# A change to a kernel

A Trainium2 kernel in Tile. Each change is traced through the code before it is run; then its result is given, and at the end why.

## The inputs

From the reference program:

~~~python
kernel_name = 'mk_conv_preact_d1_conv_nchw256_8b64b0'
def setup_inputs(seed: int = 0):
    np.random.seed(seed)
    _w = jnp.asarray
    def _rec_inputs():
        import jax
        import jax.numpy as jnp
        _gk = jax.random.key(seed)
        x = 7.22e-05 + 1 * jax.random.normal(jax.random.fold_in(_gk, 1), (32, 256, 32, 32), jnp.float32)
        return x
    x = _rec_inputs()
    def _L0_conv_setup():
        import jax, jax.numpy as jnp
        import numpy as np
        N_HEADS = 8
        EMBED_C = 256
        OUT_C = 256
        MASK_CENTER = True
        def _to_multihead(t):
            B, C, S = t.shape
            return jnp.transpose(t.reshape(B, N_HEADS, C // N_HEADS, S), (0, 1, 3, 2))
        key = jax.random.key(seed)
        ks = jax.random.split(key, 5)
        B, C, H, W = (32, 256, 32, 32)
        x = jax.random.normal(ks[0], (B, C, H, W), dtype=jnp.float32)
        s = 1.0 / np.sqrt(C)
        q_w = jax.random.normal(ks[1], (EMBED_C, C), dtype=jnp.float32) * s
        q_b = jax.random.normal(ks[2], (EMBED_C,), dtype=jnp.float32) * s
        kv_w = jax.random.normal(ks[3], (EMBED_C + OUT_C, C), dtype=jnp.float32) * s
        kv_b = jax.random.normal(ks[4], (EMBED_C + OUT_C,), dtype=jnp.float32) * s
        return {'x': x, 'q_w': q_w, 'q_b': q_b, 'kv_w': kv_w, 'kv_b': kv_b}
    _L0_conv_all = _L0_conv_setup()
    _L0_conv_in = {k: v for k, v in _L0_conv_all.items() if k in ('q_w', 'q_b', 'kv_w', 'kv_b', )}
    del _L0_conv_all
    return {
        "x": x,
        "L0_conv_q_w": _L0_conv_in["q_w"],
        "L0_conv_q_b": _L0_conv_in["q_b"],
        "L0_conv_kv_w": _L0_conv_in["kv_w"],
        "L0_conv_kv_b": _L0_conv_in["kv_b"],
    }
~~~

## The kernel

This version passes the check below. Parts that the changes do not touch are left out, as marked.

~~~python
import math
from contextlib import ExitStack
import concourse.bass as bass
import concourse.tile as tile
from concourse import mybir
from concourse.masks import make_identity
from concourse._compat import with_exitstack
F32 = mybir.dt.float32
I32 = mybir.dt.int32
AF = mybir.ActivationFunctionType
ALU = mybir.AluOpType
AX = mybir.AxisListType
ENG = mybir.EngineType
PSUM = bass.MemoryType.PSUM
P = 128
HD = 32
CPG = 8
HALF = 512
MASKED = -10000.0
LOWEST = -1.0e30
# ... lines 21 to 23 left out
SHORT = 3 * P
ROW = 64
KEYS = 64
# ... lines 27 to 36 left out
):
    nc = tc.nc
    B, C, H, W = x.shape
    S = H * W
    NG = C // P
    NB = S // P
    NH = S // HALF
    BPH = HALF // P
    SCALE = 1.0 / math.sqrt(HD)
    const = ctx.enter_context(tc.tile_pool(name="const", bufs=1))
# ... lines 47 to 54 left out
    pick = const.tile([P, HD], F32, name="pick")
# ... lines 56 to 58 left out
    nc.gpsimd.affine_select(
        out=avg, in_=avg, pattern=[[-CPG, P // CPG], [0, CPG]],
        compare_op=ALU.is_ge, fill=0.0, base=0, channel_multiplier=1,
    )
    nc.gpsimd.affine_select(
        out=avg, in_=avg, pattern=[[CPG, P // CPG], [0, CPG]],
        compare_op=ALU.is_ge, fill=0.0, base=CPG - 1, channel_multiplier=-1,
# ... lines 66 to 69 left out
    inv_last = const.tile([P, 4, HALF // HD], F32, name="inv_last")
    place = const.tile([P, 1], mybir.dt.uint32, name="place")
    nc.gpsimd.iota(place, pattern=[[0, 1]], base=0, channel_multiplier=1)
# ... lines 73 to 76 left out
    wT = const.tile([P, NG, 3 * C], F32, name="wT")
    qk_bias = const.tile([P, 2, NG], F32, name="qk_bias")
    v_bias_col = const.tile([P, NG], F32, name="v_bias_col")
    def unshifted():
        live = {}
# ... lines 82 to 84 left out
        xpool = tc.alloc_tile_pool(name="xpool", bufs=4)
        def load_part(b, g, cols):
            if (g, cols.start) == (0, 0):
                live["x", b] = xpool.tile([P, NG, S], F32, tag="x", name=f"x_{b}")
            nc.sync.dma_start(out=live["x", b][:, g, cols], in_=x_in[b, :, g, cols])
        def load(b):
            width = S if b else HALF
            for g in range(NG):
                for at in range(0, S, width):
                    load_part(b, g, slice(at, at + width))
        load(0)
        work = tc.alloc_tile_pool(name="work", bufs=2)
        qkpool = tc.alloc_tile_pool(name="qkpool", bufs=2)
        epool = tc.alloc_tile_pool(name="epool", bufs=3)
        small = tc.alloc_tile_pool(name="small", bufs=2)
        dram = tc.alloc_tile_pool(name="dram", bufs=2, space=bass.MemoryType.DRAM)
        ps_s = tc.alloc_tile_pool(name="ps_s", bufs=2, space=PSUM)
        ps_t = tc.alloc_tile_pool(name="ps_t", bufs=1, space=PSUM)
        ps_o = tc.alloc_tile_pool(name="ps_o", bufs=1, space=PSUM)
        pools = [xpool, work, qkpool, epool, small, dram, ps_s, ps_t, ps_o]
        def lone(name):
            return ps_o.tile([P, HALF], F32, tag="acc", name=name)
        def room(name):
            at = live.pop("room", None)
            if at is None:
                at = ps_s.tile([P, 2, HALF], F32, tag="sT", name=name)
                live["room"] = at
                return at[:, 0, :]
            return at[:, 1, :]
        def load_weights(junk):
# ... lines 115 to 118 left out
            for n, w in enumerate((q_w, kv_w[0:C], kv_w[C : 2 * C])):
                live["wn", n] = epool.tile([P, 4, SHORT], F32, tag=f"eh{n}", bufs=1, name=f"wn_{n}")[:, :NG, :C]
                nc.sync.dma_start(out=live["wn", n], in_=w.rearrange("(o p) c -> p o c", p=P))
            nc.sync.dma_start(out=qk_bias[:, 0, :], in_=q_b.rearrange("(g p) -> p g", p=P))
            nc.sync.dma_start(out=qk_bias[:, 1, :], in_=kv_b[0:C].rearrange("(g p) -> p g", p=P))
            nc.sync.dma_start(out=v_bias_col, in_=kv_b[C : 2 * C].rearrange("(g p) -> p g", p=P))
        def turn_weights(n):
            wn = live["wn", n]
            pt = ps_s.tile([P, 2, HALF], F32, tag="sT", name=f"wt_{n}")
            for cc in range(NG):
                for o in range(NG):
                    nc.tensor.transpose(pt[:, cc, o * P : (o + 1) * P], wn[:, o, cc * P : (cc + 1) * P], ident)
            nc.scalar.copy(wT[:, :, n * C : (n + 1) * C], pt[:, :, :C])
        def keep_busy(n, width=P):
# ... lines 133 to 147 stand in the diff
        def norm_channels(b, g):
            if g == 0:
                live["mv", b] = small.tile([P, NG, 2], F32, tag="mv", name=f"mv_{b}")
                live["st", b] = small.tile([P, NG, NH * 6], F32, tag="st", bufs=1, name=f"st_{b}")
            st = live["st", b][:, g, :].rearrange("p (c s) -> p c s", c=NH)
            def one(c):
                nc.vector.bn_stats(st[:, c, :], live["x", b][:, g, c * HALF : (c + 1) * HALF])
            steps = [lambda c=c: one(c) for c in range(NH)]
            if b == 0:
                steps.append(lambda: nc.vector.bn_aggr(live["mv", b][:, g, :], st))
            return steps
# ... lines 159 to 170 left out
        def norm_groups(b):
# ... lines 172 to 174 left out
            return [lambda g=g: nc.vector.bn_aggr(mv[:, g, :], live["eight", b][:, :, g, :]) for g in range(NG)] + [
                lambda: nc.vector.tensor_scalar(mean, mv[:, :, 0], -1.0, None, ALU.mult),
                lambda: nc.vector.tensor_scalar(rstd, mv[:, :, 1], 1e-5, None, ALU.add),
            ]
        def norm_mean(b):
            mv = live["mv", b]
            pm = lone(f"pm_{b}")
            product(pm[:, :NG], avg, mv[:, :, 0])
            live["dev", b] = small.tile([P, NG], F32, tag="dev", bufs=1, name=f"dev_{b}")
# ... lines 184 to 191 left out
        def norm_variance(b):
            pv = lone(f"pv_{b}")
            product(pv[:, :NG], avg, live.pop(("dev", b)))
# ... lines 195 to 204 left out
        def norm_apply(b, hf, g, which=(0, 1)):
            if (g, which[0]) == (0, 0):
                live["xn", b, hf] = work.tile([P, NG, HALF], F32, tag="xn", bufs=2, name=f"xn_{b}_{hf}")
            xn, xt = live["xn", b, hf][:, g, :], live["x", b][:, g, hf * HALF : (hf + 1) * HALF]
            rstd = live["rstd", b][:, g : g + 1]
            for s in which:
                to, of = blocks(xn, s), blocks(xt, s, s == 1)
                if (b, hf, s) == (0, 0, 1):
                    nc.scalar.activation(to, live["less_mean"][:, g], AF.Identity, scale=rstd)
                elif b == 0:
                    nc.vector.tensor_scalar(to, of, live["minus_mean", b][:, g : g + 1], rstd, ALU.add, ALU.mult)
                else:
                    nc.scalar.activation(to, of, AF.Identity, bias=live["shift", b][:, g : g + 1], scale=rstd)
        def project_qk(b, g, n, hf, bank=room):
            key = ("qk"[n], b, g)
            if hf == 0:
                live[key] = qkpool.tile([P, S], F32, tag="qk"[n], name=f"{'qk'[n]}_{b}_{g}")
# ... lines 222 to 231 stand in the diff
            if (g, n, hf) == (1, 1, 0):
                nc.scalar.sem_inc(copied, 1)
        def project_v(b, n, bank=room):
# ... lines 235 to 246 stand in the diff
            def qk(n, g, hf, *bank):
                return lambda: project_qk(b, g, n, hf, *bank)
            def v(n, *bank):
# ... lines 250 to 279 stand in the diff
            order, waits = [], 0
            for word in VISITS[i][4].split():
                if word == "W":
                    order.append(waits)
# ... lines 284 to 290 stand in the diff
                if isinstance(op, int) or op[2] is None:
                    continue
                later = [
                    m for m in range(n + 1, len(order))
                    if not isinstance(order[m], int) and order[m][2] == op[2] and order[m][0] != op[0]
                ]
                if later:
                    met = [k for k in order[n : later[0]] if isinstance(k, int)]
                    raised[met[-1], op[:2]] = n
            begin = order.index(0)
            ends = {n: k for (k, _), n in raised.items()}
            for n, k in ends.items():
                order_of = [m for m, x in enumerate(order) if x == k and isinstance(x, int)]
# ... lines 304 to 337 stand in the diff
            banks = [ps_s.tile([P, 2, HALF], F32, tag="sT", name=f"sT_{name}_{a}") for a in range(2)]
            tri = ps_t.tile([P, 3 * HALF], F32, tag="tri", name=f"tri_{name}")
            long_of = {j: banks[a][:, n, :] for a in range(2) for n, j in enumerate(heads[a])}
            first, rest = [], []
            for n, op in enumerate(order):
                if isinstance(op, int):
                    live["free", op] = live.get(("free", op), 0) + list(ends.values()).count(op)
                    wait = nc.tensor.wait_ge(bank_free[op], live["free", op])
                    for ins in first:
                        tc.declare_no_dep(wait.ins, ins.ins, reason="the semaphore orders them")
                    continue
# ... lines 349 to 351 left out
                if op[2] is not None:
                    if n < begin:
                        tc.no_tile_sem_insts.add(ins.ins.name)
                        first.append(ins)
                    else:
                        rest.append(ins)
            for lo in rest:
                for ins in first:
                    tc.declare_no_dep(lo.ins, ins.ins, reason="the semaphore orders them")
            for a in range(2):
                step = heads[a][1] - heads[a][0]
                nc.scalar.activation(e[:, heads[a][0] : heads[a][1] + 1 : step, :], banks[a], AF.Exp)
            if v == N - 3:
                nc.scalar.sem_inc(begun, 1)
            exp = nc.scalar.activation(
                eh[:, :, :wide], tri.rearrange("p (j q) -> p j q", q=SHORT)[:, :, :wide], AF.Exp
            )
            for ins in first:
                tc.add_to_no_dep_group(f"first_{name}", ins.ins)
                tc.add_to_no_dep_group("first", ins.ins)
            tc.declare_no_dep(exp.ins, group=f"first_{name}", reason="through the last products")
            tc.declare_fence(exp.ins, group=f"first_{name}")
            live["e", b, g, "L", i], live["e", b, g, "H", i] = e, eh
            mask(b, g, i)
        def tile_of(b, g, at):
            kind, i, cols = at
            return live["e", b, g, kind, i][:, :, cols]
        def values(b, v, part):
            g, i = divmod(v, len(VISITS))
            hf, *parts = PRODUCTS[i]
            total = sum(map(len, parts))
            for n, (at, kb, of) in enumerate(parts[part], part * len(parts[0])):
                first, last = FIRST[hf] == i and n == 0, LAST[hf] == i and n == total - 1
                if first:
                    live["acc"] = lone(f"acc_{b}_{g}_{hf}")
                acc, e = live["acc"], tile_of(b, g, at)
                for j in range(4):
                    h = 4 * g + j
                    nc.tensor.matmul(
                        acc[HD * j : HD * (j + 1), of], lhsT=live["v", b][:, kb, h * HD : (h + 1) * HD],
                        rhs=e[:, j, :], start=first, stop=last, skip_group_check=True,
                    )
            if part and LAST[hf] == i:
                if (b, g, hf) == (B - 1, NG - 1, NH - 1):
                    live["num", b, NH * g + hf] = acc
                else:
                    num = work.tile([P, HALF], F32, tag="num", bufs=8, name=f"num_{b}_{g}_{hf}")
                    nc.scalar.copy(num, acc)
                    live["num", b, NH * g + hf] = num
        def add_keys(b, v):
            g, i = divmod(v, len(VISITS))
            def one(to, at):
                to = tile_of(b, g, to)
                nc.vector.tensor_add(to, to, tile_of(b, g, at))
            hf = PRODUCTS[i][0]
            if LAST[hf] == i:
                live["sum", b, g, hf] = live["e", b, g, "L", hf]
            return [lambda pair=pair: one(*pair) for pair in ADDS[i]]
        def in_turn(chains):
            chains = [list(c) for c in chains]
            while any(chains):
# ... lines 413 to 415 left out
        def fold(b, n, rows):
            total = live["sum", b, *divmod(n, NH)]
            if (n, rows) == (1, HD):
                nc.gpsimd.drain()
            if (n, rows) == (1, 2 * HD):
                nc.gpsimd.wait_ge(begun, b + 1)
            if (n, rows) == (3, 2 * HD):
                nc.gpsimd.wait_ge(copied, b + 2)
            nc.gpsimd.dma_start(out=total[:rows], in_=total[rows : 2 * rows], accum_op=ALU.add)
        def stack(b, n):
            if n == 0:
                live["folded", b] = work.tile([P, 4, HALF], F32, tag="folded", bufs=1, name=f"folded_{b}")
            total = live.pop(("sum", b, *divmod(n, NH)))
            nc.sync.dma_start(out=live["folded", b][n * HD : (n + 1) * HD], in_=total[:HD])
        def sum_folded(b, heads):
            if heads.start == 0:
                live["rows", b] = small.tile([P, ROW], F32, tag="rows", name=f"rows_{b}")
            def turn(j):
                live["turned", j] = small.tile([P, HALF], F32, tag="turned", name=f"turned_{b}_{j}")
                nc.vector.transpose(live["turned", j], live["folded", b][:, j, :])
            def reduce(j):
                nc.vector.tensor_reduce(
                    live["rows", b][:, j * HALF // HD : (j + 1) * HALF // HD],
                    live.pop(("turned", j)).rearrange("p (k r) -> p k r", r=HD), AX.X, ALU.add,
                )
            return [lambda j=j, f=f: f(j) for f in (turn, reduce) for j in heads]
        def sum_keys(pd, e, of, start=True, stop=True):
            for j in range(4):
                nc.tensor.matmul(
                    pd[HD * j : HD * (j + 1), of], lhsT=pick, rhs=e[:, j, :],
                    start=start, stop=stop, skip_group_check=True,
                )
        def sums(n, parts, more=True):
# ... lines 449 to 451 left out
            for k, (at, of) in enumerate(parts):
                sum_keys(
                    live["pd", n], tile_of(B - 1, n // NH, at), of, start and k == 0, k == len(parts) - 1 and not more
# ... lines 455 to 457 left out
            elif not more:
                live["den", n] = small.tile([P, HALF], F32, tag="den", bufs=2, name=f"den_{n}")
                nc.scalar.copy(live["den", n], live["pd", n])
        def check(b):
            rows = live["rows", b]
            def both():
                nc.vector.scalar_tensor_tensor(in_range, rows, SUM_MIN, in_range, ALU.is_ge, ALU.mult)
                nc.vector.scalar_tensor_tensor(in_range, rows, SUM_MAX, in_range, ALU.is_le, ALU.mult)
            return [both]
        def invert(b, between=lambda: None):
            rows = live["rows", b]
# ... lines 469 to 471 left out
            nc.vector.reciprocal(inv, rows)
# ... lines 473 to 476 left out
            nc.sync.dma_start(
                out=spread.rearrange("a n j (m c) -> (n j m) a c", c=HD), in_=turned.rearrange("p (a c) -> p a c", a=2),
            )
        def with_scores(ahead=0):
            v = live["visit"]
            more = [n for i in range(v + 1, v + 1 + ahead) for n in PROGRAMS[i % len(VISITS)][1].values()]
            nc.sync.wait_ge(bank_free[0], live["free", 0] + more.count(0))
        def spread_inverses(b, h):
            if h == 0:
                live["rb", b] = work.tile([P, 4, HALF], F32, tag="rb", bufs=1, name=f"rb_{b}")
            nc.sync.dma_start(
                out=live["rb", b][h * HD : (h + 1) * HD],
                in_=live["spread", b][h // 2, :, h % 2, :].unsqueeze(0).broadcast_to([HD, 4, HALF]),
            )
        def invert_here(b, n, within=slice(0, HALF)):
            if ("rb", b) not in live:
                live["rb", b] = work.tile([P, 4, HALF], F32, tag="folded", bufs=1, name="rb_last")
            k = (within.stop - within.start) // HD
            turned = small.tile([P, HALF], F32, tag="turned", name=f"turned_{b}_{n}_{within.start}")[:, : k * HD]
            inv = inv_last[:, n, within.start // HD : within.stop // HD]
            return [
                lambda: nc.vector.transpose(turned, live["den", n][:, within]),
                lambda: nc.vector.reciprocal(inv, turned.rearrange("p (k r) -> p k r", r=HD)[:, :, 0]),
                lambda: nc.vector.transpose(
                    live["rb", b][:, n, within].rearrange("p (k r) -> p k r", r=HD),
                    inv.unsqueeze(2).broadcast_to([P, k, HD]),
                ),
            ]
        def finish(b, n, within=slice(0, HALF), later=None, queue=nc.sync):
            g, hf = divmod(n, NH)
# ... lines 507 to 519 stand in the diff
                if later is None:
# ... lines 521 to 530 stand in the diff
            last = inv_last.rearrange("p n k -> p (n k)")
            bounds = [small.tile([P, ROW], F32, tag=tag, name=f"{tag}_last") for tag in ("rows", "inv")]
            nc.gpsimd.tensor_scalar(bounds[0], last, 1.0 / SUM_MAX, None, ALU.is_ge)
            nc.gpsimd.tensor_scalar(bounds[1], last, 1.0 / SUM_MIN, None, ALU.is_le)
            pc = room("pc")
            for n, part in enumerate([in_range] + bounds):
                nc.tensor.matmul(pc[0:1, :ROW], lhsT=ones, rhs=part, start=n == 0, stop=n == 2)
            count = const.tile([1, 1], F32, name="count")
            nc.scalar.activation(pc[0:1, :ROW], pc[0:1, :ROW], AF.Identity, accum_out=count)
            inside = const.tile([1, 1], I32, name="inside")
            nc.scalar.copy(inside, count)
# ... lines 542 to 579 stand in the diff
        FIRST, LAST = (0, 2), (1, 4)
# ... lines 581 to 593 stand in the diff
                (("L", 1, Q(2, 4)), ("D", 3, Q(0, 2))),
# ... lines 595 to 605 stand in the diff
        def when(i, f, where=at):
            where.setdefault(i, []).append(f)
        def prepare(b, whens):
            for n, f in zip(whens, [
                lambda: norm_channels(b, 0), lambda: norm_channels(b, 1), lambda: norm_gather(b), lambda: norm_spread(b),
                lambda: norm_groups(b), lambda: norm_rstd(b),
            ] + [lambda hf=hf, g=g: norm_apply(b, hf, g) for hf, g in ((0, 0), (0, 1), (1, 0))]
              + [lambda s=s: norm_apply(b, 1, 1, (s,)) for s in range(2)]):
                if n is None:
                    in_turn([f() or []])
                elif isinstance(n, tuple):
                    n[1].setdefault(n[0], []).insert(len(beside.get(n[0], ())) if n[1] is beside else 0, f)
                else:
                    when(n, f, after)
        def between():
            for chain in live["chains"]:
# ... lines 622 to 629 stand in the diff
        SPREAD = (1, 1, 3, 4)
        FINISH = (N + 11, N + 11, N + 12, N + 13)
        every = range(4)
        ALIGN = 52, 0, 16
        with tc.manual_schedule(engines={ENG.PE, ENG.Activation, ENG.DVE, ENG.Pool, ENG.SP}):
            junk = small.tile([P, 1], F32, tag="most", name="junk")
            nc.scalar.activation(junk, ones, AF.Exp)
            load_weights(junk)
            for _ in range(ALIGN[0]):
                nc.vector.drain()
            for _ in range(ALIGN[1]):
                nc.gpsimd.wait_ge(live["arrived"], 1)
            keep_busy(56, HD)
# ... lines 643 to 645 left out
            keep_busy(6, HD)
            odd = work.tile([P, 4, HALF], F32, tag="folded", bufs=1, name="less_mean")[:, 0, :]
            live["less_mean"] = odd.rearrange("p (g n t) -> p g n t", g=NG, t=P)
            for g in range(NG):
                nc.scalar.activation(
                    live["less_mean"][:, g], blocks(live["x", 0][:, g, :HALF], 1, True), AF.Identity,
# ... lines 652 to 657 left out
            for _ in range(ALIGN[2]):
                nc.sync.drain()
            norm_deviation(0)
            norm_variance(0)
            turn_weights(0)
            norm_rstd(0)
            for hf in range(NH):
                for g in range(NG):
                    norm_apply(0, hf, g)
                if hf == 0:
                    turn_weights(1)
                    keep_busy(1)
# ... lines 670 to 676 stand in the diff
                    when(n, f)
            if B > 1:
                prepare(1, (None, None, None, None, (1, beside), 2, 3, 4, 6, 6, 7))
            for b in range(B):
                first, last = b * N, b == B - 1
                if b >= 1:
                    for n, f in zip(PROJECT, projections(b)):
                        when(first + n, f)
                if b >= 2:
                    for n in range(NG * NH):
                        cols = slice(n % NH * HALF, (n % NH + 1) * HALF)
                        v = max(first - 2 * N + LOAD, 0)
                        if n % NH == 0:
                            when(v, lambda n=n: with_scores(n // NH))
                        when(v, lambda b=b, n=n, cols=cols: load_part(b, n // NH, cols))
                    prepare(b, [
                        (first + n, {5: at}.get(k, beside)) if k in (0, 1, 4, 5) else first + n for k, n in enumerate(PREPARE)
                    ])
                if not last:
                    for n in every:
                        v = first + SUMS[n]
                        when(v, lambda b=b, n=n: fold(b, n, 2 * HD), at if n == 0 else after)
                        when(v + 1, lambda b=b, n=n: fold(b, n, HD), after)
                        when(first + STACK[n], lambda b=b, n=n: stack(b, n), at if n else after)
                    late = b == B - 2
                    v = first + N + (4 if late else 5)
                    when(v, lambda b=b: sum_folded(b, every[:2]), beside)
                    when(v + 1, lambda b=b: sum_folded(b, every[2:]), beside)
# ... lines 705 to 710 left out
                    if not late:
                        when(first + FINISH[0], lambda b=b: check(b), beside)
                    for n in every:
                        v = first + (N + 8 + n // 2 if late else FINISH[n])
                        later = None if late else lambda send, first=first, v=v, n=n: when(*((first + 2 * N + 3, send) if n < 2 else (v + 1, send, after)))
                        when(v, lambda b=b, n=n, later=later: finish(b, n, later=later), beside)
                else:
                    when(first + 4, lambda: sums(0, WHOLE_OF[:1], False), after)
                    when(first + 7, lambda: sums(1, WHOLE_OF[1:2], False))
                    when(first + 8, lambda: sums(2, WHOLE_OF[2:3] + FIRST_ROWS, False))
                    for n, v in enumerate((6, 7, 8)):
                        when(first + v, lambda b=b, n=n: in_turn([invert_here(b, n)]), after)
                        when(first + v, lambda b=b, n=n: in_turn([finish(b, n)]), after)
            for i in range(B * N + 1):
                live["visit"] = i
                live.pop("room", None)
                if i < B * N:
                    scores(*divmod(i, N))
                b, v = divmod(i - 1, N)
                if i == B * N:
                    sums(3, FOURTH, False)
                live["chains"] = [f() for f in beside.pop(i, ())]
                if i:
                    values(b, v, 0)
                for f in at.pop(i, ()):
# ... lines 736 to 740 left out
                if i == B * N - 1:
                    sums(3, WHOLE_OF[3:] + SECOND + THIRD)
                for f in after.pop(i, ()):
                    f()
            assert not at and not after and not beside
# ... lines 746 to 748 left out
        for ins in nc.cur_bb.bb.instructions:
            if "TilePoolBoundary op=release" in ins.concise():
                tc.declare_no_dep(ins, group="first", reason="exponentials behind them are waited for")
        return inside
    def shifted():
        with ExitStack() as inner:
            pool = inner.enter_context(tc.tile_pool(name="g_pool", bufs=1))
            ps = inner.enter_context(tc.tile_pool(name="g_ps", bufs=1, space=PSUM))
            v_bias = pool.tile([P, C], F32, name="v_bias")
            nc.sync.dma_start(out=v_bias, in_=kv_b[C : 2 * C].rearrange("(o c) -> o c", o=1).broadcast_to([P, C]))
# ... lines 759 to 761 left out
            nc.gpsimd.iota(hidden_i, pattern=[[-P, NB]], base=S, channel_multiplier=-1)
# ... lines 763 to 766 left out
            nc.gpsimd.affine_select(
                out=mask, in_=mask, pattern=[[-1, 2 * S]],
                compare_op=ALU.is_gt, fill=LOWEST, base=S, channel_multiplier=1,
# ... lines 770 to 772 left out
            nc.gpsimd.affine_select(
                out=head_rows, in_=head_rows, pattern=[[-HD, 4]],
                compare_op=ALU.is_ge, fill=0.0, base=0, channel_multiplier=1,
            )
            nc.gpsimd.affine_select(
                out=head_rows, in_=head_rows, pattern=[[HD, 4]],
                compare_op=ALU.is_ge, fill=0.0, base=HD - 1, channel_multiplier=-1,
# ... lines 780 to 782 left out
            for j in range(4):
                nc.gpsimd.memset(head_cols[:, j * (P + HD) : j * (P + HD) + HD], 1.0)
            with tc.For_i(0, B, 1) as b:
                xt = pool.tile([P, NG, S], F32, name="g_x")
                nc.sync.dma_start(out=xt, in_=x_in[bass.ds(b, 1)].rearrange("o p g s -> p (o g) s"))
                mv = pool.tile([P, NG, 2], F32, name="g_mv")
                for g in range(NG):
                    st = pool.tile([P, NH, 6], F32, name="g_st")
                    for c in range(NH):
                        nc.vector.bn_stats(st[:, c, :], xt[:, g, c * HALF : (c + 1) * HALF])
                    nc.vector.bn_aggr(mv[:, g, :], st)
                pp = ps.tile([P, HALF], F32, name="g_pp")
                nc.tensor.matmul(pp[:, :NG], lhsT=avg, rhs=mv[:, :, 0], start=True, stop=True)
                mean = pool.tile([P, NG], F32, name="g_mean")
                nc.scalar.activation(mean, pp[:, :NG], AF.Identity, scale=-1.0)
                dev = pool.tile([P, NG], F32, name="g_dev")
                nc.gpsimd.tensor_tensor(dev, mv[:, :, 0], mean, ALU.add)
                nc.gpsimd.tensor_tensor(dev, dev, dev, ALU.mult)
                nc.gpsimd.tensor_tensor(dev, dev, mv[:, :, 1], ALU.add)
                nc.tensor.matmul(pp[:, :NG], lhsT=avg, rhs=dev, start=True, stop=True)
                rstd = pool.tile([P, NG], F32, name="g_rstd")
                nc.scalar.activation(rstd, pp[:, :NG], AF.Identity, bias=eps)
                nc.gpsimd.tensor_tensor(rstd, rstd, power, ALU.pow)
                xn = pool.tile([P, NG, S], F32, name="g_xn")
                for g in range(NG):
                    nc.vector.tensor_scalar(
                        xn[:, g, :], xt[:, g, :], mean[:, g : g + 1], rstd[:, g : g + 1], ALU.add, ALU.mult
                    )
                v = pool.tile([P, NB * C], F32, name="g_v")
                still = pool.tile([P, NG, P], F32, name="g_still")
                for k in range(NB):
                    for cc in range(NG):
# ... lines 815 to 821 left out
                with tc.For_i(0, NG, 1) as g:
                    qk = pool.tile([P, 2 * S], F32, name="g_qk")
                    for n in range(2):
                        nc.gpsimd.tensor_copy(still, wT[:, :, bass.ds(n * C + g * P, P)])
                        for hf in range(NH):
                            for cc in range(NG):
                                nc.tensor.matmul(
                                    pp, lhsT=still[:, cc, :], rhs=xn[:, cc, hf * HALF : (hf + 1) * HALF],
# ... lines 830 to 837 left out
                    with tc.For_i(0, NB, 1) as i, tc.For_i(0, 4, 1) as j:
# ... lines 839 to 873 left out
                        cols = bass.ds(g * S + i * P, P)
# ... lines 875 to 886 left out
def kernel(**inputs):
# ... lines 888 to 894 left out
    for name in _INS:
        a = _np.ascontiguousarray(inputs[name])
        arrays[f"in_{name}_dram"] = a
        args.append(nc.dram_tensor(f"in_{name}_dram", a.shape, _mybir.dt.from_np(a.dtype), kind="ExternalInput").ap())
    shape = inputs["x"].shape
    args.append(nc.dram_tensor("out_0_dram", shape, _mybir.dt.float32, kind="ExternalOutput").ap())
# ... lines 901 to 904 left out
~~~

## The check

Each version is built for the chip and then run in the instruction-level simulator with its race detector on. The run must end, and the outputs must be finite and agree with the reference within bounds. A version can fail by a data race, a semaphore race, a deadlock, NaN or inf, wrong values, a read of memory that it has not written, or a refusal by the build. The simulator fills memory that was never written with NaN and refuses most reads of bytes that still belong to an earlier tile. Tile gives a tile its slot at its first write; tiles of one tag take their slots in the order in which the code first writes them, while other ready work may be reordered; a deadlock over slots is found when the kernel is built. The race detector takes semaphore waits and drains, with what follows from them, as order. Queue order serves between TensorE's matmuls and transposes, except in the row-tile case below; on another engine it does not order a compute instruction's write after an earlier compute instruction's read, whatever the distance. It also counts as data races, when nothing orders them, two engines on one PSUM bank and 32-partition quadrant, reads included; two matmuls from different row tiles of one tiling mode into one bank and quadrant; and two Pool instructions in which different Q7 cores both read or both write the same 16 partitions, the cores being counted from each operand's start partition. A wait on an engine's compute instruction covers its earlier compute instructions. Most reads of SBUF or PSUM bytes last written under another tensor's name are refused, padding included.

## Change 1, to the kernel above

~~~diff
--- before.py
+++ after.py
@@ -133,15 +133,12 @@
             pt = ps_s.tile([P, 2, HALF], F32, tag="sT", name="busy")
             for _ in range(n):
                 nc.tensor.matmul(pt[:width, 0, :width], lhsT=ident[:, :width], rhs=ident[:, :width], start=True, stop=True)
-        def product(out, lhsT, rhs, start=True, stop=True, more=1):
+        def product(out, lhsT, rhs, start=True, stop=True):
             for c in range(P // HD):
-                part, n = slice(HD * c, HD * (c + 1)), more if c == 0 else 1
-                width = rhs.shape[-1] // n
-                for k in range(n):
-                    cols = slice(k * width, (k + 1) * width)
-                    nc.tensor.matmul(
-                        out[part, cols], lhsT=lhsT[:, part], rhs=rhs[:, cols], start=start, stop=stop, skip_group_check=True
-                    )
+                part = slice(HD * c, HD * (c + 1))
+                nc.tensor.matmul(
+                    out[part], lhsT=lhsT[:, part], rhs=rhs, start=start, stop=stop, skip_group_check=True
+                )
         def blocks(tokens, s, turned=False):
             of = tokens.rearrange("p (n t) -> p n t", t=P)[:, s::2, :]
             return of[:, :, ::-1] if turned else of
@@ -222,10 +219,12 @@
             cols = slice(hf * HALF, (hf + 1) * HALF)
             pp = bank(f"pp_{b}_{g}_{n}_{hf}")
             for cc in range(NG):
-                product(
-                    pp, wT[:, cc, n * C + g * P : n * C + (g + 1) * P], live["xn", b, hf][:, cc, :],
-                    start=cc == 0, stop=cc == NG - 1, more=2 if (g, n, cc) == (0, 0, NG - 1) else 1,
-                )
+                of = live["xn", b, hf][:, cc, :]
+                for s in range(2):
+                    product(
+                        blocks(pp, s), wT[:, cc, n * C + g * P : n * C + (g + 1) * P], blocks(of, s, n == 0 and s == 1),
+                        start=cc == 0, stop=cc == NG - 1,
+                    )
             nc.scalar.activation(
                 live[key][:, cols], pp, AF.Identity, bias=qk_bias[:, n, g : g + 1], scale=(SCALE, 1.0)[n],
             )
@@ -235,12 +234,12 @@
             if n == 0:
                 live["v", b] = work.tile([P, NB, C], F32, tag="v", name=f"v_{b}")
             pp = bank(f"ppv_{b}_{n}").rearrange("p (s c) -> p s c", c=C)
-            hf, at = divmod(2 * n * P, HALF)
+            hf, at = divmod(2 * n, BPH)
             for s in range(2):
-                tokens = slice(at + s * P, at + (s + 1) * P)
                 for cc in range(NG):
                     product(
-                        pp[:, s, :], live["xn", b, hf][:, cc, tokens], wT[:, cc, 2 * C : 3 * C], start=cc == 0, stop=cc == NG - 1,
+                        pp[:, s, :], live["xn", b, hf][:, cc, (at + s) * P : (at + s + 1) * P], wT[:, cc, 2 * C : 3 * C],
+                        start=cc == 0, stop=cc == NG - 1,
                     )
             nc.scalar.copy(live["v", b][:, 2 * n : 2 * n + 2, :], pp)
         def projections(b):
@@ -250,30 +249,40 @@
                 return lambda: project_v(b, n, *bank)
             early = [lone] if b == 0 else []
             return [
-                qk(0, 0, 0, *early), qk(1, 0, 0), qk(0, 0, 1, *early), v(0, *early), qk(1, 0, 1), qk(0, 1, 0, lone),
-                qk(1, 1, 0), v(1), v(2), v(3), qk(0, 1, 1), qk(1, 1, 1, lone),
+                qk(0, 0, 0, *early), qk(1, 0, 0), qk(0, 0, 1, *early), v(0, lone), qk(1, 0, 1), v(1, *early),
+                qk(0, 1, 0), qk(1, 1, 0), qk(0, 1, 1, lone), v(2), qk(1, 1, 1), v(3),
             ]
         def both(label, kb, first, width, at=0):
-            return [(label, c, at, kb, first, width) for c in (0, KEYS)]
-        def row(kb, blocks, more=()):
+            return [(label, c, [at], kb, first, width) for c in (0, KEYS)]
+        def pair(kb):
             return [
-                ("o", 0, 0, kb + 1, (kb + 1) * P, KEYS), ("o", KEYS, 0, kb + 1, (kb + 1) * P, P),
-                ("e", 0, KEYS, kb, kb * P, blocks * P),
-                ("e", KEYS, P, kb, kb * P + KEYS, blocks * P - KEYS),
-            ] + list(more)
+                ("e", 0, [0], kb, kb * P, 2 * P), ("e", KEYS, [KEYS], kb, kb * P + KEYS, 2 * P - KEYS),
+                ("o", 0, [2 * P], kb + 1, (kb + 1) * P + KEYS, KEYS), ("o", KEYS, [0, 2 * P], kb + 1, (kb + 1) * P, P),
+            ]
         def pieces(i):
             kb, first, short, _, _ = VISITS[i]
             ops = {}
             for j in range(4):
-                for label, c, at, k, q, width in short:
-                    at += j * SHORT
-                    while width:
-                        bank = at // HALF
-                        n = min(width, (bank + 1) * HALF - at)
-                        ops.setdefault((j, label, bank), []).append((j, c, bank, at, k, q, n))
-                        at, q, width = at + n, q + n, width - n
+                for label, c, places, k, q, width in short:
+                    width //= len(places)
+                    parts = {}
+                    for n, at in enumerate(places):
+                        at, of, left = at + j * SHORT, q + n * width, width
+                        while left:
+                            bank = at // HALF
+                            n = min(left, (bank + 1) * HALF - at)
+                            parts.setdefault(bank, []).append((at, of, n))
+                            at, of, left = at + n, of + n, left - n
+                    for bank, of in parts.items():
+                        step = of[-1][0] - of[0][0]
+                        ops.setdefault((j, label, bank), []).append(
+                            (j, c, bank, of[0][0], k, of[0][1], sum(n for _, _, n in of), step)
+                        )
                 for label, a, b in (("L", 0, HALF), ("La", 0, HALFBANK), ("Lb", HALFBANK, HALF)):
-                    ops[j, label, None] = [(j, c, None, a, kb, first + a, b - a) for c in (0, KEYS)]
+                    ops[j, label, None] = [(j, c, None, a, kb, first + a, b - a, 0) for c in (0, KEYS)]
+                if i == 0:
+                    ops[j, "L", None] = [(j, 0, None, 0, kb, first, HALF, 0), (j, KEYS, None, KEYS, kb, first + KEYS, HALF - KEYS, 0)]
+                    ops[j, "z", None] = [(j, KEYS, None, 0, BPH, BPH * P + KEYS, KEYS, 0)]
             return ops
         def program(i):
             named = pieces(i)
@@ -284,7 +293,7 @@
                     waits += 1
                 else:
                     j, label = int(word[0]), word[1:]
-                    key = (j, label, None) if label[0] == "L" else (j, label[:-1], int(label[-1]))
+                    key = (j, label, None) if label[0] in "Lz" else (j, label[:-1], int(label[-1]))
                     order += named[key]
             raised = {}
             for n, op in enumerate(order):
@@ -304,34 +313,44 @@
                 assert n < begin <= order_of[0]
             return order, ends, begin
         def score(b, g, to, op):
-            j, c, _, at, kb, first, width = op
+            j, c, _, at, kb, first, width, step = op
             rows = slice(HD * j, HD * (j + 1))
+            to, of = to[c : c + KEYS, at : at + max(width, step + width // 2)], live["q", b, g][rows, first : first + width]
+            if step:
+                to, of = [part.rearrange("p (a t) -> p a t", t=width // 2) for part in (to, of)]
+                to = to[:, :: 2 * step // width, :]
             return nc.tensor.matmul(
-                to[c : c + KEYS, at : at + width], lhsT=live["k", b, g][rows, kb * P + c : kb * P + c + KEYS],
-                rhs=live["q", b, g][rows, first : first + width], start=True, stop=True, skip_group_check=True,
+                to, lhsT=live["k", b, g][rows, kb * P + c : kb * P + c + KEYS], rhs=of, start=True, stop=True, skip_group_check=True
             )
-        def select(to, of, odd):
+        def select(to, of, odd=0, first=0):
             nc.gpsimd.affine_select(
-                out=to, in_=of, pattern=[[0, 4], [(1, -1)[odd], P]], compare_op=ALU.is_gt, fill=0.0, base=0,
-                channel_multiplier=(-1, 1)[odd],
+                out=to, in_=of, pattern=[[0, 4], [1, to.shape[-1]]], compare_op=ALU.is_gt, fill=0.0,
+                base=first - (P - 1 if odd else 0), channel_multiplier=1 if odd else -1,
             )
         def mask(b, g, i):
             e, eh = live["e", b, g, "L", i], live["e", b, g, "H", i]
             if i == 0:
-                select(e[:, :, :P], e[:, :, :P], 0)
+                corner = live["e", b, g, "C", i] = epool.tile([P, 4, P], F32, tag="c", bufs=1, name=f"corner_{b}_{g}")
+                select(corner[:, :, KEYS:], e[:, :, :KEYS], first=KEYS)
+                select(e[:, :, :P], e[:, :, :P])
                 nc.gpsimd.memset(e[0:1, :, 0:1], 1.0)
+                nc.gpsimd.tensor_copy(corner[:KEYS, :, KEYS:], eh[:KEYS, :, :KEYS])
+                select(eh[:, :, :P], eh[:, :, :P], 1)
+            elif i == 2:
+                select(live["e", b, g, "C", 0][:, :, :KEYS], eh[:, :, :KEYS])
                 select(eh[:, :, :P], eh[:, :, :P], 1)
             elif i < 4:
-                square = epool.tile([P, 4, 2 * P], F32, tag="d", bufs=3, name=f"diagonal_{b}_{g}_{i}")
+                square = epool.tile([P, 4, 2 * P], F32, tag="d", bufs=2, name=f"diagonal_{b}_{g}_{i}")
                 live["e", b, g, "D", i] = square
-                for s in range(2):
-                    select(square[:, :, s * P : (s + 1) * P], eh[:, :, (1 - s) * KEYS : (3 - s) * KEYS], s)
+                select(square[:, :, :P], eh[:, :, :P])
+                for n in (0, 1):
+                    select(square[:, :, P + n * KEYS : P + (n + 1) * KEYS], eh[:, :, 2 * n * P : 2 * n * P + KEYS], 1, n * KEYS)
         def scores(b, v):
             g, i = divmod(v, len(VISITS))
             name = f"{b}_{g}_{i}"
             _, _, short, sooner, _ = VISITS[i]
             order, ends, begin = PROGRAMS[i]
-            wide = max(at + width for _, _, at, _, _, width in short)
+            wide = max(at[-1] + width // len(at) for _, _, at, _, _, width in short)
             e = epool.tile([P, 4, HALF], F32, tag="e0" if i < 2 else "e", bufs=4 if i < 2 else 3, name=f"e_{name}")
             eh = epool.tile([P, 4, SHORT], F32, tag=f"eh{(b * N + v) % 3}", bufs=1, name=f"eh_{name}")
             heads = [sooner, [j for j in range(4) if j not in sooner]]
@@ -507,13 +526,8 @@
             cols = slice(hf * HALF + within.start, hf * HALF + within.stop)
             num, rb, xt = live["num", b, n], live["rb", b][:, n, within], live["x", b]
             num = num[:, within]
-            start, count = within.start // P, (within.stop - within.start) // P
-            def add(s):
-                nc.vector.scalar_tensor_tensor(
-                    blocks(rb, s), blocks(num, s, (start + s) % 2 == 1), v_bias_col[:, g : g + 1],
-                    blocks(xt[:, g, cols], s), ALU.add, ALU.add,
-                )
             def end():
+                nc.vector.scalar_tensor_tensor(rb, num, v_bias_col[:, g : g + 1], xt[:, g, cols], ALU.add, ALU.add)
                 if cols.start == 0:
                     nc.vector.tensor_copy(rb[:, 0:1], xt[:, g, 0:1])
                 send = lambda: queue.dma_start(out=x_out[b, :, g, cols], in_=rb)
@@ -521,10 +535,7 @@
                     send()
                 else:
                     later(send)
-            parts = min(count, 2)
-            return [lambda: nc.vector.tensor_mul(num, num, rb)] + [lambda s=s: add(s) for s in range(parts - 1)] + [
-                lambda: (add(parts - 1), end())
-            ]
+            return [lambda: nc.vector.tensor_mul(num, num, rb), end]
         def end_last(b):
             both = [slice(0, HALF - P), slice(HALF - P, HALF)]
             in_turn([invert_here(b, 3, part) for part in both])
@@ -542,38 +553,36 @@
             in_turn([finish(b, 3, part, queue=nc.sync if part.start == 0 else nc.scalar) for part in both])
             return inside
         Q = lambda a, b: slice(int(a * P), int(b * P))
-        WHOLE = "1s0 2s1 3s2 0L 2L 1L 3L W 0s0 1s1 W 2s2"
         VISITS = [
-            (0, 0, both("s", 1, P, 3 * P), (0, 2), WHOLE),
-            (0, HALF, row(2, 2), (2, 3), "2e2 1e1 3La 0e0 0o0 3Lb 2L 1L 0L W 3e2 3o2 2e1 W 1o0 2o1 1e0"),
             (
-                1, HALF, row(4, 1, both("x", 5, 6 * P, P + KEYS, P + KEYS)), (2, 3),
-                "1e1 2x2 0x0 3Lb 0o0 1x1 2Lb 0e0 3La 1Lb 2La W 0Lb 3o2 1La 3x2 W 2o1 0La 2e1 1o0 3e2 1e0 2x1",
+                0, 0, [
+                    ("y", 0, [0], 4, 4 * P + KEYS, KEYS), ("s", 0, [KEYS], 1, P + KEYS, 3 * P - KEYS),
+                    ("s", KEYS, [0], 1, P, 3 * P),
+                ], (2, 3), "2s2 0z 1s1 0y0 3L 0s0 2L 1z 1L 3z 2z 0L W 3s2 2s1 2y1 W 1s0 3y2 1y0",
             ),
+            (0, HALF, pair(2), (2, 3), "1o1 2o2 3La 0o0 1e1 0e0 2L 1L 3Lb 0L W 3o2 2e1 3e2 W 1o0 1e0 2o1"),
             (
-                2, HALF, row(6, 2, both("x", 5, 7 * P + KEYS, KEYS, 2 * P + KEYS)), (0, 1),
-                "3x2 1o0 2o1 0Lb 1e0 2e1 3e2 1Lb 3o2 0La 2Lb 1La 3Lb W 0o0 2La 0e0 3La 1e1 0x0 W 2e2 2x2 1x1",
+                1, HALF, [
+                    ("a", 0, [0], 4, 4 * P, KEYS), ("o", 0, [KEYS], 5, 5 * P + KEYS, 3 * P - KEYS),
+                    ("o", KEYS, [0], 5, 5 * P, 3 * P),
+                ], (2, 3), "2o2 1o1 3L 0o0 0a0 2L 1L 0L W 3o2 2o1 2a1 W 1o0 1a0 3a2",
             ),
-            (3, HALF, both("s", 4, 5 * P, 3 * P), (0, 2), WHOLE),
+            (2, HALF, pair(6), (2, 3), "1o1 2o2 3La 0o0 1e1 0e0 2L 1L 3Lb 0L W 3o2 2e1 3e2 W 1o0 1e0 2o1"),
+            (3, HALF, both("s", 4, 5 * P, 3 * P), (0, 2), "1s0 2s1 3s2 0L 2L 1L 3L W 0s0 1s1 W 2s2"),
         ]
         N = NG * len(VISITS)
         PROGRAMS = [program(i) for i in range(len(VISITS))]
         PRODUCTS = [
             (0, [], [(("L", 0, Q(0, 4)), 0, Q(0, 4))]),
             (
-                0, [(("H", 0, Q(0, 3)), 1, Q(1, 4)), (("H", 1, Q(1.5, 2.5)), 2, Q(3, 4))],
+                0, [(("H", 0, Q(0, 3)), 1, Q(1, 4)), (("H", 1, Q(1, 2)), 2, Q(3, 4))],
                 [(("D", 1, Q(0, 1)), 2, Q(2, 3)), (("D", 1, Q(1, 2)), 3, Q(3, 4))],
             ),
             (1, [(("L", 1, Q(0, 4)), 0, Q(0, 4))], [(("L", 2, Q(0, 4)), 1, Q(0, 4))]),
-            (
-                1, [(("L", 3, Q(0, 4)), 2, Q(0, 4)), (("H", 2, Q(1.5, 3)), 5, Q(2, 3.5))], [
-                    (("H", 3, Q(2.5, 3)), 5, Q(3.5, 4)),
-                    (("D", 2, Q(0, 1)), 4, Q(0, 1)), (("D", 2, Q(1, 2)), 5, Q(1, 2)),
-                ],
-            ),
+            (1, [(("L", 3, Q(0, 4)), 2, Q(0, 4)), (("H", 2, Q(0, 3)), 5, Q(1, 4))], [(("C", 0, Q(0, 1)), 4, Q(0, 1))]),
             (
                 1, [(("L", 4, Q(0, 4)), 3, Q(0, 4)), (("H", 4, Q(0, 3)), 4, Q(1, 4))], [
-                    (("H", 3, Q(1.5, 2.5)), 6, Q(3, 4)), (("D", 3, Q(0, 1)), 6, Q(2, 3)), (("D", 3, Q(1, 2)), 7, Q(3, 4)),
+                    (("H", 3, Q(1, 2)), 6, Q(3, 4)), (("D", 3, Q(0, 1)), 6, Q(2, 3)), (("D", 3, Q(1, 2)), 7, Q(3, 4)),
                 ],
             ),
         ]
@@ -581,13 +590,13 @@
         ADDS = [
             [],
             [
-                (("L", 0, Q(1, 4)), ("H", 0, Q(0, 3))), (("L", 0, Q(3, 4)), ("H", 1, Q(1.5, 2.5))),
+                (("L", 0, Q(1, 4)), ("H", 0, Q(0, 3))), (("L", 0, Q(3, 4)), ("H", 1, Q(1, 2))),
                 (("L", 0, Q(2, 4)), ("D", 1, Q(0, 2))),
             ],
-            [(("L", 1, Q(2, 3.5)), ("H", 2, Q(1.5, 3))), (("L", 1, Q(0, 4)), ("L", 2, Q(0, 4)))],
+            [(("L", 1, Q(1, 4)), ("H", 2, Q(0, 3))), (("L", 1, Q(0, 4)), ("L", 2, Q(0, 4)))],
             [
-                (("L", 1, Q(3, 4)), ("H", 3, Q(1.5, 2.5))), (("L", 1, Q(0, 2)), ("D", 2, Q(0, 2))),
-                (("L", 1, Q(3.5, 4)), ("H", 3, Q(2.5, 3))), (("L", 1, Q(0, 4)), ("L", 3, Q(0, 4))),
+                (("L", 1, Q(0, 1)), ("C", 0, Q(0, 1))), (("L", 1, Q(3, 4)), ("H", 3, Q(1, 2))),
+                (("L", 1, Q(0, 4)), ("L", 3, Q(0, 4))),
             ],
             [
                 (("L", 1, Q(1, 4)), ("H", 4, Q(0, 3))), (("L", 1, Q(0, 4)), ("L", 4, Q(0, 4))),
@@ -595,11 +604,10 @@
             ],
         ]
         WHOLE_OF = [(("L", n % NH, Q(0, 4)), Q(0, 4)) for n in range(NG * NH)]
-        FIRST_ROWS = [(("H", 0, Q(0, 3)), Q(1, 4)), (("D", 1, Q(0, 2)), Q(2, 4)), (("H", 1, Q(1.5, 2.5)), Q(3, 4))]
-        SECOND = [(("L", 2, Q(0, 4)), Q(0, 4)), (("H", 2, Q(1.5, 3)), Q(2, 3.5))]
+        FIRST_ROWS = [(("H", 0, Q(0, 3)), Q(1, 4)), (("D", 1, Q(0, 2)), Q(2, 4)), (("H", 1, Q(1, 2)), Q(3, 4))]
+        SECOND = [(("L", 2, Q(0, 4)), Q(0, 4)), (("H", 2, Q(0, 3)), Q(1, 4))]
         THIRD = [
-            (("L", 3, Q(0, 4)), Q(0, 4)), (("D", 2, Q(0, 2)), Q(0, 2)),
-            (("H", 3, Q(1.5, 2.5)), Q(3, 4)), (("H", 3, Q(2.5, 3)), Q(3.5, 4)),
+            (("L", 3, Q(0, 4)), Q(0, 4)), (("C", 0, Q(0, 1)), Q(0, 1)), (("H", 3, Q(1, 2)), Q(3, 4)),
         ]
         FOURTH = [(("D", 3, Q(0, 2)), Q(2, 4)), (("L", 4, Q(0, 4)), Q(0, 4)), (("H", 4, Q(0, 3)), Q(1, 4))]
         at, after, beside = {}, {}, {}
@@ -622,8 +630,8 @@
                 if chain:
                     chain.pop(0)()
                     return
-        PROJECT = (-5, -4, -2, -3, 0, 1, 1, -1, 2, 4, 3, 6)
-        PREPARE = (-13, -12, -10, -10, -9, -8, -7, -6, -4, -4, -3)
+        PROJECT = (-5, -4, -3, -4, -2, -1, 0, 1, 1, 2, 3, 4)
+        PREPARE = (-13, -12, -10, -10, -9, -8, -7, -6, -5, -4, -4)
         SUMS = (4, 6, 8, 11)
         STACK = (6, 9, 11, 14)
         LOAD = 5
@@ -670,7 +678,7 @@
                     turn_weights(2)
                     nc.vector.tensor_scalar_mul(qk_bias[:, 0, :], qk_bias[:, 0, :], SCALE)
             units = projections(0)
-            for n, f in zip((None, None, 0, None, 0, 1, 1, 1) + PROJECT[8:], units):
+            for n, f in zip((None,) * 5 + (0,) + PROJECT[6:], units):
                 if n is None:
                     f()
                 else:
~~~

### Trace

1. Hunks in order.
   - `product`: loses `more`; writes `out[part]` for four 32-row slices, `rhs` whole.
   - `project_qk`: two half-products per `cc`, into `blocks(pp, s)`; queries read odd blocks of `xn` turned.
   - `project_v`: same slices, respelled.
   - `projections`: order and banks (`lone`/`room`).
   - `both`, `row` → `pair`, `pieces`, `program`, `score`: lists of places, an eighth field `step`, new label `z`.
   - `select`, `mask`: general base, new tile `corner` (tag "c", 1 buffer), tag "d" from 3 to 2.
   - `scores`: `wide`.
   - `finish`: one add, no turning back.
   - `VISITS`, `PRODUCTS`, `ADDS`, `SECOND`, `THIRD`, `FIRST_ROWS`: new column ranges and the kind "C".
   - `PROJECT`, `PREPARE`, and the zip for image 0.

2. Token order. `norm_apply` writes odd blocks of `xn` from `blocks(xt, s, s == 1)`, so column t of an odd block holds token 127-t. Keys and values keep that. Queries read `blocks(of, s, n == 0 and s == 1)`, which turns odd blocks again, so they come out natural. The output columns follow the queries, so `finish` may add `num` to `xt` without turning. This is consistent.

3. Masks under that order. Odd diagonal: key 127-p must be below query t, so p + t - 127 > 0; `base=first - (P - 1 if odd else 0)` with `channel_multiplier=1` gives exactly this. Even: -p + t + first > 0, correct. The masks close.

4. `pieces` for `pair(2)`, head 0: the last entry has places [0, 256], `width` 128//2 = 64, parts (0, q, 64) and (256, q+64, 64), both bank 0, so one op of width 128 and step 256. In `score`, `to` spans 0 to max(128, 256+64) = 320, is split into 5 runs of 64, stepped by 512//128 = 4: runs 0 and 4. Query columns split into two runs of 64. The free sizes match, [2, 64]. Head 1 (base 384): places 384 (bank 0) and 640 (bank 1) give separate ops with step 0. Head 2 (768): 768 in bank 1, 1024 in bank 2. Head 3 (1152): 1152 and 1408, both bank 2. The string names 0o0, 1o0, 1o1, 2o1, 2o2, 3o2, and 0e0, 1e0, 1e1, 2e1, 3e2: every piece once.

5. Are all bytes that the last exponential, the one into `eh`, reads written? `wide` is 256+64 = 320 for `pair`. Rows 0-63: e covers 0-256, o covers 256-320. Rows 64-127: o covers 0-64 and 256-320, e covers 64-256. For visit 0, `wide` is 384: rows 0-63 by y (0-64) and s (64-384), rows 64-127 by s. Nothing is left unwritten.

6. Visit 0's "L" rows 64-127 start at column 64; "z" fills columns 0-64 with keys of block 4 and queries 576-640. `corner[:, :, KEYS:]` takes those rows, then rows 0-63 from `eh` ("y"). Visit 2 writes `corner[:, :, :KEYS]` from "a". Once `corner` has taken its rows of `e`, still in visit 0, `select(e[:, :, :P], ...)` zeroes p ≥ 64, t < 64, so the borrowed corner does not leak. `corner` is read as ("C", 0) only in `PRODUCTS[3]`, `ADDS[3]` and `THIRD`, after visit 2's write. "z" and "y" need the second half of q and k before visit 0: for image 0 the first five units run at once, qk(0, 0, 1) and qk(1, 0, 1) among them; for later images they are at -3 and -2. This is closed by `(None,) * 5 + (0,) + PROJECT[6:]`, 12 entries for 12 units.

7. SBUF: "c" is 4·128·4 = 2 KiB, while one "d" buffer of 4 KiB goes. The space shrinks.

8. `project_v`: s outside, cc inside. Columns of s = 0 finish both cc before s = 1 issues `start`. A start clears bits and not data, so finished columns keep their sums. Correct.

9. `project_qk` has the opposite nesting. The lines are `for cc in range(NG):` then `for s in range(2):` then `product(blocks(pp, s), ..., start=cc == 0, stop=cc == NG - 1)`. `pp` is [128, 512] fp32, which is 2 KiB, one bank. `blocks(pp, 0)` is columns 0-127 and 256-383; `blocks(pp, 1)` is 128-255 and 384-511. Is a start per half safe when both halves share a bank and their groups are both open?

10. By hand for quadrant 0 (`part` = 0:32), NG = 2:
    - cc=0, s=0, start: bits of the bank in this quadrant cleared, then set on the even columns; data A0.
    - cc=0, s=1, start: the Trainium skill's page "PSUM — Partial Sum Buffer" says a first matmul clears the bits over the whole 2 KiB bank in the quadrants written, whichever bytes it writes. The even columns' bits go clear; the odd columns are set, data B0.
    - cc=1, s=0, no start: the bits on even columns are clear, so it overwrites. A0 is lost, the data is A1 alone.
    - cc=1, s=1, no start: bits set, B0 + B1.

    Quadrants 1 to 3 go the same way, since each `product` visits all four before the next. That page also says that two groups open in one bank and quadrant cannot both use the flag, and that no error is raised. `skip_group_check=True` asks for no group check.

11. Does anything restore A0? The next instruction is `nc.scalar.activation(live[key][:, cols], pp, AF.Identity, ...)`, which reads `pp` as it stands. Every q and k call goes this way, for all b, g, n and hf; the middle trip (b=5, g=1, n=1, hf=0) and the last (b=31, g=1, n=1, hf=1) repeat the four steps. So q and k of blocks 0, 2, 4 and 6 lack channels 0-127. TensorE writes land in issue order, so the result is the same on every schedule.

12. Could the fallback `shifted()` hide it? It would need the sums to fall outside `SUM_MIN` and `SUM_MAX`, whose lines are left out. Dropping half the channels makes those scores smaller in size, so sums of exponentials move towards the key count; nothing printed pushes them out of range. The values stay finite.

13. Remaining places. `blocks(of, s, True)` gives TensorE a moving operand with an inner step of -1 and [128, 2, 128]: 256 columns, within 512; the Trainium skill does not forbid the negative step there. `finish` leaves two steps, both on VectorE with SBUF inputs (the last `num` is a PSUM accumulator, one PSUM input per instruction). `norm_apply` feeds the second half by -4, before its first use at -3.

14. Weighing. The layout, masks and pieces hold together. The certain fault is the second start in the same bank, which makes the even half overwrite rather than accumulate. It raises no race and no refusal, and the numbers are finite. Attention weights that use half-summed queries and keys will be off far beyond rounding. The forecast is wrong values.

Verdict before the run: it gives wrong values (chance of passing: 4 in 100).

### Result

The version read memory that it had not written, or went out of bounds.

~~~text
RuntimeError: Attempt to read data for sbuf tensor xn_1_1_1011 (id: 70) accessed memory that's potentially conflicting with
  - xn_0_1_325 (line 204, id: 32)
~~~

## Trying a fix

The message says a read of `xn_1_1` (image 1, second half) touched bytes still owned by `xn_0_1`: its slot was taken, but those bytes were not yet written. N is 10, so `PROJECT[2]` = -3 puts image 1's `qk(0, 0, 1)` into `at` of visit 7. `prepare(1, ...)` still gives the last `norm_apply(1, 1, 1, (1,))` visit 7, in `after`, which runs later: channel group 1's odd blocks are missing. The new `PROJECT` set it off; step 13 checked only `PREPARE`. The repair must write them by visit 6. `xn_0_1` is last read by `v(3)` at visit 4, so 6 suits, like -4 in `PREPARE`, and leaves the projections alone. Step 10's second start in `project_qk` is mended as well.

~~~diff
--- before.py
+++ after.py
@@ -219,7 +219,7 @@
             cols = slice(hf * HALF, (hf + 1) * HALF)
             pp = bank(f"pp_{b}_{g}_{n}_{hf}")
-            for cc in range(NG):
-                of = live["xn", b, hf][:, cc, :]
-                for s in range(2):
+            for s in range(2):
+                for cc in range(NG):
+                    of = live["xn", b, hf][:, cc, :]
                     product(
                         blocks(pp, s), wT[:, cc, n * C + g * P : n * C + (g + 1) * P], blocks(of, s, n == 0 and s == 1),
@@ -685,5 +685,5 @@
                     when(n, f)
             if B > 1:
-                prepare(1, (None, None, None, None, (1, beside), 2, 3, 4, 6, 6, 7))
+                prepare(1, (None, None, None, None, (1, beside), 2, 3, 4, 6, 6, 6))
             for b in range(B):
                 first, last = b * N, b == B - 1
~~~

All four block sets of `xn_1_1` are now written in `after` of visit 6, before the projection in `at` of visit 7. With s outside, each half finishes both channel groups before the next start clears the bank's bits, and a start leaves finished data in place, as in `project_v`. No tile or instruction is added. The remaining risk is a race or an ordering in left-out lines, hidden by the early stop; the masks, pieces and bank waits recount correctly. Chance of passing: 83 in 100.

The patched version passed the check.

The run confirms that the refusal is gone, with values in bounds. The patch cures the fault: `norm_apply(1, 1, 1, (1,))` is traced ahead of its reader, and no part of the change is given up. "must write them by visit 6" is too strict: a place earlier in visit 7's `at` would also put the write ahead of the read (not run). The `project_qk` hunk was not tested alone, and the patched version was not run on a chip.

## Why change 1 failed

The check decides the case: most reads of bytes last written under another tensor's name are refused, this one among them. Each trip runs `for f in at.pop(i, ())` before `for f in after.pop(i, ())`, so a writer in `after` comes too late for a reader in `at` of the same visit. On a chip, image 1's queries of the first head group, in the odd blocks of the second half, would use image 0's stale values for channels 128-255 (not run). The kernel before the change was protected by -2 in that place, visit 8.

The trace in hindsight. Step 13 went wrong: "`norm_apply` feeds the second half by -4, before its first use at -3". That holds for `PREPARE`, used only for `b >= 2`. Image 1 has its own tuple in `prepare(1, ...)`, printed and untouched by the change, and it was assumed to follow. Laying its last 7, in `after`, against 10 - 3 = 7, in `at`, would have shown the late write. Step 6 likewise placed the later images' units at -3 and -2 without asking when image 1's `xn` is complete, and step 14 forecast wrong values where the run ended in a refusal.

The fault of steps 9 and 10 is sound by the skill page on PSUM. It was not reached as a verdict (not run), since the refusal came first. The patched version does not have it: `for s in range(2):` now stands outside `for cc in range(NG):`.

To carry over. When a change moves a consumer to an earlier visit, compare its visit, its list (`at` before `after`) and its place in that list with those of its producers for every image, including a first one with a schedule of its own that the diff leaves alone.
